# A change to a kernel

A Trainium2 kernel in Tile for eight cores. Each change is traced through the code before it is run; then its result is given, and at the end why.

## The inputs

From the reference program:

~~~python
kernel_name = 'mk_seq_preln_d1_jaxref_r4_da95c1'
_drawn_inputs = setup_float32
def setup_float32(seed: int=0):
    np.random.seed(seed)
    _w = jnp.asarray
    def _L0_attn_setup():
        import jax, jax.numpy as jnp
        import numpy as np
        B, S, D = (4, 512, 256)
        key = jax.random.key(0)
        k1, k2, k3, k4 = jax.random.split(key, 4)
        x = jax.random.normal(k1, (B, S, D), dtype=jnp.float32)
        Qw = jax.random.normal(k2, (D, D), dtype=jnp.float32) / 40
        Kw = jax.random.normal(k3, (D, D), dtype=jnp.float32) / 40
        Vw = jax.random.normal(k4, (D, D), dtype=jnp.float32) / 40
        return {'x': x, 'Qw': Qw, 'Kw': Kw, 'Vw': Vw}
    _L0_attn_in = _L0_attn_setup()
    def _L0_ffn_setup():
        import jax, jax.numpy as jnp
        import numpy as np
        D_IN, D_H, D_OUT = (256, 256, 256)
        D_MOE = 1024
        N_EXPERTS = 8
        TOP_K = 2
        key = jax.random.key(0)
        ks = jax.random.split(key, 10)
        s = lambda d: 1.0 / np.sqrt(d)
        x = jax.random.normal(ks[0], (2, 512, D_IN), dtype=jnp.float32)
        W_in = jax.random.normal(ks[1], (D_IN, D_H), dtype=jnp.float32) * s(D_IN)
        b_in = jnp.zeros((D_H,), jnp.float32)
        W_gate = jax.random.normal(ks[2], (D_H, N_EXPERTS), dtype=jnp.float32) * s(D_H)
        b_gate = jnp.zeros((N_EXPERTS,), jnp.float32)
        W1 = jax.random.normal(ks[3], (N_EXPERTS, D_H, D_MOE), dtype=jnp.float32) * s(D_H)
        b1 = jnp.zeros((N_EXPERTS, D_MOE), jnp.float32)
        W2 = jax.random.normal(ks[4], (N_EXPERTS, D_MOE, D_H), dtype=jnp.float32) * s(D_MOE)
        b2 = jnp.zeros((N_EXPERTS, D_H), jnp.float32)
        W_out = jax.random.normal(ks[5], (D_H, D_OUT), dtype=jnp.float32) * s(D_H)
        b_out = jnp.zeros((D_OUT,), jnp.float32)
        return {'x': x, 'W_in': W_in, 'b_in': b_in, 'W_gate': W_gate, 'b_gate': b_gate, 'W1': W1, 'b1': b1, 'W2': W2, 'b2': b2, 'W_out': W_out, 'b_out': b_out}
    _L0_ffn_in = _L0_ffn_setup()
    _d = {'L0_attn_x': _L0_attn_in['x'], 'L0_attn_Qw': _L0_attn_in['Qw'], 'L0_attn_Kw': _L0_attn_in['Kw'], 'L0_attn_Vw': _L0_attn_in['Vw'], 'L0_ffn_W_in': _L0_ffn_in['W_in'], 'L0_ffn_b_in': _L0_ffn_in['b_in'], 'L0_ffn_W_gate': _L0_ffn_in['W_gate'], 'L0_ffn_b_gate': _L0_ffn_in['b_gate'], 'L0_ffn_W1': _L0_ffn_in['W1'], 'L0_ffn_b1': _L0_ffn_in['b1'], 'L0_ffn_W2': _L0_ffn_in['W2'], 'L0_ffn_b2': _L0_ffn_in['b2'], 'L0_ffn_W_out': _L0_ffn_in['W_out'], 'L0_ffn_b_out': _L0_ffn_in['b_out']}
    _x0 = _d['L0_attn_x']
    _d['L0_attn_x'] = jax.random.normal(jax.random.fold_in(jax.random.key(0), 1), (1, 4096, 256), dtype=_x0.dtype)
    del _x0
    return _d
def setup_float32(seed=0):
    import zlib
    import numpy as np
    out = dict(_drawn_inputs(seed))
    spreads = {'L0_ffn_b_in': (0.0, 0.1),
     'L0_ffn_b_gate': (0.0, 0.1),
     'L0_ffn_b1': (0.0, 0.1),
     'L0_ffn_b2': (0.0, 0.1),
     'L0_ffn_b_out': (0.0, 0.1)}
    factors = {}
    for name, (base, spread) in spreads.items():
        noise = np.random.default_rng([zlib.crc32(name.encode()), seed]).standard_normal(out[name].shape)
        drawn = base * np.exp(spread * noise) if base else spread * noise
        out[name] = jnp.asarray(drawn.astype(out[name].dtype))
    for name, factor in factors.items():
        out[name] = (out[name] * factor).astype(out[name].dtype)
    return out
def setup_inputs():
    return {k: jnp.asarray(v).astype(jnp.bfloat16) for k, v in setup_float32(0).items()}
~~~

## The kernel

This version passes the check below. Parts that the changes do not touch are left out, as marked.

~~~python
import ml_dtypes
import numpy as np
from concourse import bass, mybir
BF = mybir.dt.bfloat16
F32 = mybir.dt.float32
ACT = mybir.ActivationFunctionType
ALU = mybir.AluOpType
AX = mybir.AxisListType
ENG = mybir.EngineType
D = 256
# ... lines 11 to 16 stand in the diff
    for g in gens:
        for _ in g:
            pass
def merge(main, side, lead=0, per=1):
    n = 0
    done = False
    for _ in main:
        n += 1
        if n > lead and not done:
            for _ in range(per):
                if next(side, "end") == "end":
                    done = True
                    break
    for _ in side:
        pass
def kernel(tc, ins, outs):
    nc = tc.nc
    out = outs[0]
    x2d = ins["L0_attn_x"][0]
    k = np.arange(128)[None, :, None]
# ... lines 37 to 42 stand in the diff
        tc.tile_pool(name="const", bufs=1) as cpool,
# ... lines 44 to 49 stand in the diff
        def bank(dt=F32):
            n = 512 if dt == F32 else 1024
            return psp.tile([128, n], dt, tag="bank", name="bank")
        mask = cpool.tile([128, 16], BF, name="mask")
        xo = cpool.tile([128, 4, D], BF, name="xo")
        wq = cpool.tile([128, 2, D], BF, name="wq")
        wk = cpool.tile([128, 2, D], BF, name="wk")
        winT = cpool.tile([128, 2, D], BF, name="winT")
        wv = cpool.tile([128, 2, D], BF, name="wv")
        win = cpool.tile([128, 2, D], BF, name="win")
        wout = cpool.tile([128, 2, D], BF, name="wout")
        wg = cpool.tile([128, 2, NE], BF, name="wg")
        b1r = cpool.tile([64, 128], BF, name="b1r")
        b2 = cpool.tile([NE, D], BF, name="b2")
        bin_c = cpool.tile([128, 2], BF, name="bin_c")
        bin_b = cpool.tile([128, D], BF, name="bin_b")
        bout_b = cpool.tile([128, D], BF, name="bout_b")
        bg_b = cpool.tile([128, NE], BF, name="bg_b")
        xa = [big.tile([128, 4, D + 8], BF, name=f"xa{g}") for g in range(8)]
        xT = [big.tile([128, 2, 512], BF, name=f"xT{g}") for g in range(8)]
        w1 = [big.tile([128, 2, 1024], BF, name=f"w1_{e}") for e in range(NE)]
        w2 = [big.tile([128, 8, D], BF, name=f"w2_{e}") for e in range(NE)]
        def two(ap):
            return ap.rearrange("(c p) n -> p c n", p=128)
        def load_xa(eng, g):
            eng.dma_start(out=xa[g][:, :, 0:D], in_=x2d[512 * g : 512 * (g + 1), :].rearrange("(j p) d -> p j d", p=128))
        def load_xT(g):
            nc.sync.dma_start_transpose(out=xT[g][:], in_=x2d[512 * g : 512 * (g + 1), :])
        nc.scalar.dma_start(out=wk[:], in_=two(ins["L0_attn_Kw"][:, :]))
        nc.scalar.dma_start(out=wq[:], in_=two(ins["L0_attn_Qw"][:, :]))
        nc.sync.dma_start(
            out=xo[:],
            in_=x2d.rearrange("(t p r) d -> p t r d", p=128, r=8)[:, :, bass.ds(pid, 1), :].rearrange("p t r d -> p t (r d)"),
# ... lines 83 to 91 left out
        ident = cpool.tile([128, 128], BF, name="ident")
        identf = cpool.tile([128, 128], F32, name="identf")
        upp = cpool.tile([128, 128], BF, name="upp")
        onesb = cpool.tile([128, 128], BF, name="onesb")
        meanb = cpool.tile([128, 128], BF, name="meanb")
        meanf = cpool.tile([128, 128], F32, name="meanf")
        iot = cpool.tile([128, CAP], BF, name="iot")
        epsc = cpool.tile([128, 1], F32, name="epsc")
        nc.vector.memset(epsc[:], EPS)
        nc.vector.memset(onesb[:], 1.0)
        nc.vector.memset(meanb[:], 1.0 / D)
# ... lines 103 to 108 stand in the diff
            if i:
                nc.gpsimd.memset(t[:, 0 : 16 * i], 0.0)
            pbuf.append(t)
        for g in range(4, 8):
# ... lines 113 to 119 stand in the diff
        nc.sync.dma_start(out=wg[:], in_=two(ins["L0_ffn_W_gate"][:, :]))
        for g in range(4, 8):
            load_xT(g)
        nc.sync.dma_start(out=bin_c[:], in_=ins["L0_ffn_b_in"][:].rearrange("(c p) -> p c", p=128))
        nc.sync.dma_start(out=bin_b[:], in_=ins["L0_ffn_b_in"][:].unsqueeze(0).broadcast_to([128, D]))
        nc.sync.dma_start(out=bg_b[:], in_=ins["L0_ffn_b_gate"][:].unsqueeze(0).broadcast_to([128, NE]))
        nc.sync.dma_start(out=b1r[:], in_=ins["L0_ffn_b1"][:, :].rearrange("e (m p) -> (e m) p", p=128))
        nc.sync.dma_start(out=b2[:], in_=ins["L0_ffn_b2"][:, :])
        for e in range(NE):
            nc.sync.dma_start(out=w1[e][:], in_=two(ins["L0_ffn_W1"][e]))
            nc.sync.dma_start(out=w2[e][:], in_=two(ins["L0_ffn_W2"][e]))
            if e == 2:
                nc.sync.dma_start(out=bout_b[:], in_=ins["L0_ffn_b_out"][:].unsqueeze(0).broadcast_to([128, D]))
                nc.sync.dma_start(out=wout[:], in_=two(ins["L0_ffn_W_out"][:, :]))
        def var256(st, n, pool, tagp):
            dd = pool.tile([128, n], F32, name=tagp + "dd")
            vv = pool.tile([128, n], F32, name=tagp + "vv")
            nc.vector.tensor_tensor(out=dd[:], in0=st[:, :, 1], in1=st[:, :, 4], op=ALU.subtract)
            nc.vector.tensor_tensor(out=vv[:], in0=st[:, :, 2], in1=st[:, :, 5], op=ALU.add)
            nc.vector.tensor_tensor(out=dd[:], in0=dd[:], in1=dd[:], op=ALU.mult)
            nc.vector.scalar_tensor_tensor(out=vv[:], in0=dd[:], scalar=64.0, in1=vv[:], op0=ALU.mult, op1=ALU.add)
# ... lines 141 to 146 stand in the diff
            wkm = cpool.tile([128, 2], F32, name="wkm")
            kp = bank(BF)
            qp = bank(BF)
            for src, ps in ((wk, kp), (wq, qp)):
                for c in range(2):
                    for m in range(2):
                        nc.tensor.transpose(ps[:, m * D + c * 128 : m * D + (c + 1) * 128], src[:, c, m * 128 : (m + 1) * 128], ident[:])
            nc.vector.tensor_reduce(out=wkm[:], in_=kp[:, 0:512].rearrange("p (c n) -> p c n", c=2), axis=AX.X, op=ALU.add)
            nc.scalar.copy(out=wqT[:].rearrange("p c n -> p (c n)"), in_=qp[:, 0:512])
            nc.vector.tensor_scalar(out=wkm[:], in0=wkm[:], scalar1=1.0 / D, scalar2=None, op0=ALU.mult)
            for c in range(2):
                nc.vector.tensor_scalar(out=wkTc[:, c, :], in0=kp[:, c * D : (c + 1) * D], scalar1=wkm[:, c : c + 1], scalar2=1.0 / 16.0, op0=ALU.subtract, op1=ALU.mult)
            aps = bank()
# ... lines 160 to 162 left out
            nc.scalar.copy(out=A[:].rearrange("p c n -> p (c n)"), in_=aps[:])
        def own(h):
            st = work.tile([128, 2, 6], F32, name="sto")
            for i in range(2):
                nc.vector.bn_stats(out=st[:, i, :], in_=xo[:, 2 * h + i, :])
            yield
            vv = var256(st, 2, work, "o")
            me = work.tile([128, 2], F32, name="meo")
            rs = work.tile([128, 2], F32, name="rso")
            nmr = work.tile([128, 2], F32, name="nmr")
            nc.scalar.activation(out=rs[:], in_=vv[:], func=ACT.Ln, bias=epsc[:], scale=1.0 / D)
            nc.vector.tensor_tensor(out=me[:], in0=st[:, :, 1], in1=st[:, :, 4], op=ALU.add)
            nc.scalar.activation(out=rs[:], in_=rs[:], func=ACT.Exp, scale=-0.5)
            yield
            nc.vector.tensor_scalar(out=me[:], in0=me[:], scalar1=0.5, scalar2=None, op0=ALU.mult)
            nc.vector.scalar_tensor_tensor(out=nmr[:], in0=me[:], scalar=-1.0, in1=rs[:], op0=ALU.mult, op1=ALU.mult)
            xn = work.tile([128, 2, D], BF, name="xno")
            nc.vector.tensor_scalar(out=xn[:, 0, :], in0=xo[:, 2 * h, :], scalar1=me[:, 0:1], scalar2=rs[:, 0:1], op0=ALU.subtract, op1=ALU.mult)
            nc.scalar.activation(out=xn[:, 1, :], in_=xo[:, 2 * h + 1, :], func=ACT.Identity, scale=rs[:, 1:2], bias=nmr[:, 1:2])
            xnT = work.tile([128, 2, 256], BF, name="xnoT")
            tps = bank(BF)
            for i in range(2):
                for c in range(2):
                    nc.tensor.transpose(tps[:, c * 256 + i * 128 : c * 256 + (i + 1) * 128], xn[:, i, c * 128 : (c + 1) * 128], ident[:])
            yield
            nc.vector.tensor_copy(out=xnT[:].rearrange("p c n -> p (c n)"), in_=tps[:, 0:512])
            qps = bank()
            for m in range(2):
                for c in range(2):
                    nc.tensor.matmul(qps[:, m * 256 : (m + 1) * 256], lhsT=A[:, c, m * 128 : (m + 1) * 128], rhs=xnT[:, c, :], start=(c == 0), stop=(c == 1))
            yield
            nc.scalar.copy(out=qT[h][:].rearrange("p c n -> p (c n)"), in_=qps[:])
            yield
        opsum = {}
        rs_g = [None] * 8
        lr_g = [None] * 8
        def stats(g):
            st = work.tile([128, 4, 6], F32, name="st")
            for j in range(4):
                nc.vector.bn_stats(out=st[:, j, :], in_=xa[g][:, j, 0:D])
                if j == 1:
                    yield
            yield
            vv = var256(st, 4, work, "s")
            ln = work.tile([128, 4], F32, name="ln")
            rs = cpool.tile([128, 4], F32, name=f"rs{g}")
            lr = cpool.tile([128, 4], F32, name=f"lr{g}")
            rs_g[g] = rs
            lr_g[g] = lr
            nc.scalar.activation(out=ln[:], in_=vv[:], func=ACT.Ln, bias=epsc[:], scale=1.0 / D)
            nc.vector.tensor_scalar(out=lr[:], in0=ln[:], scalar1=-0.5, scalar2=None, op0=ALU.mult)
            nc.scalar.activation(out=rs[:], in_=ln[:], func=ACT.Exp, scale=-0.5)
            nc.scalar.activation(out=xa[g][:, :, D : D + 1], in_=ln[:].unsqueeze(2), func=ACT.Exp, scale=0.5)
            yield
        def attention(h, lag=2):
            nkb = 16 * (h + 1)
            q = []
            def pv(kb, p, off0):
                g, j = divmod(kb, 4)
                for i in range(2):
                    t = 2 * h + i
                    if kb >= 8 * (t + 1):
                        continue
                    if kb == 0:
                        opsum[t] = bank()
                    off = off0[i]
                    nc.tensor.matmul(
                        opsum[t][:, 0 : D + 1],
                        lhsT=p[:, off : off + 128],
                        rhs=xa[g][:, j, 0 : D + 1],
                        start=(kb == 0),
                        stop=(kb == 8 * t + 7),
                    )
            for kb in range(nkb):
                g, j = divmod(kb, 4)
                rk = kb - 16 * h
                sp = bank()
                if rk < 0:
                    lo, n = 0, 256
                    p = work4.tile([128, 256], BF, name="pfull")
                    rel = 0
                    off0 = (0, 128)
                else:
                    lo, n = 16 * rk, 256 - 16 * rk
                    p = pbuf[rk % 8]
                    base = 128 * (rk // 8)
                    rel = lo - base
                    off0 = (0 - base, 128 - base)
                for c in range(2):
                    nc.tensor.matmul(sp[:, 0:n], lhsT=xT[g][:, c, j * 128 : (j + 1) * 128], rhs=qT[h][:, c, lo:256], start=(c == 0), stop=(c == 1))
                nc.scalar.activation(out=p[:, rel : rel + n], in_=sp[:, 0:n], func=ACT.Exp, scale=rs_g[g][:, j : j + 1], bias=lr_g[g][:, j : j + 1])
                if rk >= 0:
                    nc.gpsimd.tensor_tensor(out=p[:, rel : rel + 16], in0=p[:, rel : rel + 16], in1=mask[:], op=ALU.mult)
                q.append((kb, p, off0))
                if len(q) > lag:
                    pv(*q.pop(0))
                yield
            while q:
                pv(*q.pop(0))
                yield
# ... lines 263 to 266 left out
        b1T = cpool.tile([128, 64], F32, name="b1T")
        def prep_weights():
            for src, dst in ((wv, wvc), (win, winc)):
                ps = bank()
                for c in range(2):
                    nc.tensor.matmul(ps[:, 0:D], lhsT=meanb[:], rhs=src[:, c, :], start=(c == 0), stop=(c == 1))
                for c in range(2):
                    nc.vector.tensor_tensor(out=dst[:, c, :], in0=src[:, c, :], in1=ps[:, 0:D], op=ALU.subtract)
                yield
            wgf = cpool.tile([128, 2, NE], F32, name="wgf")
            ps = bank()
            for m in range(2):
                for c in range(2):
                    nc.tensor.matmul(ps[:, m * NE : (m + 1) * NE], lhsT=winT[:, c, m * 128 : (m + 1) * 128], rhs=wg[:, c, :], start=(c == 0), stop=(c == 1))
            nc.vector.tensor_copy(out=wgf[:].rearrange("p c n -> p (c n)"), in_=ps[:, 0 : 2 * NE])
            yield
            ps = bank()
            for c in range(2):
                nc.tensor.matmul(ps[:, 0:NE], lhsT=meanf[:], rhs=wgf[:, c, :], start=(c == 0), stop=(c == 1))
            for c in range(2):
                nc.vector.tensor_tensor(out=wgc[:, c, :], in0=wgf[:, c, :], in1=ps[:, 0:NE], op=ALU.subtract)
            yield
            binr = cpool.tile([128, 2, 128], BF, name="binr")
            for c in range(2):
                nc.gpsimd.tensor_copy(out=binr[:, c, :], in_=bin_c[:, c : c + 1].broadcast_to([128, 128]))
            ps = bank()
            for c in range(2):
                nc.tensor.matmul(ps[:, 0:NE], lhsT=binr[:, c, :], rhs=wg[:, c, :], start=(c == 0), stop=(c == 1))
            nc.vector.tensor_tensor(out=gb[:], in0=ps[:, 0:NE], in1=bg_b[:], op=ALU.add)
            yield
            ps = bank(BF)
            nc.tensor.transpose(ps[:, 0:64], b1r[:], ident[0:64, 0:64])
            nc.vector.tensor_copy(out=b1T[:], in_=ps[:, 0:64])
            yield
# ... lines 301 to 306 stand in the diff
            st = work.tile([128, 2, 6], F32, name="st2")
# ... lines 308 to 313 stand in the diff
                nc.scalar.copy(out=ob[:], in_=opsum[t][:, 0:D])
                nc.vector.reciprocal(out=rden[:, i : i + 1], in_=opsum[t][:, D : D + 1])
                tp = bank(BF)
                for c in range(2):
                    nc.tensor.transpose(tp[:, c * 128 : (c + 1) * 128], ob[:, c * 128 : (c + 1) * 128], ident[:])
                tps.append(tp)
            yield
            yps = []
            for i in range(2):
                oT = work4.tile([128, 2, 128], BF, name="oT")
                nc.vector.tensor_copy(out=oT[:].rearrange("p c n -> p (c n)"), in_=tps[i][:, 0:256])
                yp = bank()
                for c in range(2):
                    nc.tensor.matmul(yp[:, 0:D], lhsT=oT[:, c, :], rhs=wvc[:, c, :], start=(c == 0), stop=(c == 1))
                yps.append(yp)
            yield
            xps = []
            for i in range(2):
                t = 2 * h + i
                nc.vector.scalar_tensor_tensor(out=x2[:, t, :], in0=yps[i][:, 0:D], scalar=rden[:, i : i + 1], in1=xo[:, t, :], op0=ALU.mult, op1=ALU.add)
                xp = bank()
                for c in range(2):
                    nc.tensor.transpose(xp[:, c * 128 : (c + 1) * 128], x2[:, t, c * 128 : (c + 1) * 128], identf[:])
                xps.append(xp)
            yield
            for i in range(2):
                t = 2 * h + i
                nc.vector.bn_stats(out=st[:, i, :], in_=x2[:, t, :])
                nc.scalar.copy(out=x2Tf[:, i].rearrange("p c n -> p (c n)"), in_=xps[i][:, 0:256])
            vv = var256(st, 2, work, "p")
            rs = work.tile([128, 2], F32, name="rs2")
            nc.scalar.activation(out=rs[:], in_=vv[:], func=ACT.Ln, bias=epsc[:], scale=1.0 / D)
            nc.scalar.activation(out=rs[:], in_=rs[:], func=ACT.Exp, scale=-0.5)
            yield
            lp = bank()
            for i in range(2):
                for c in range(2):
                    nc.tensor.matmul(lp[:, i * NE : (i + 1) * NE], lhsT=x2Tf[:, i, c, :], rhs=wgc[:, c, :], start=(c == 0), stop=(c == 1))
            nc.gpsimd.tensor_copy(out=x2Tb[:], in_=x2Tf[:])
            for i in range(2):
                nc.vector.scalar_tensor_tensor(out=lg[:, i, :], in0=lp[:, i * NE : (i + 1) * NE], scalar=rs[:, i : i + 1], in1=gb[:], op0=ALU.mult, op1=ALU.add)
            yield
            m8 = work.tile([128, 2, NE], F32, name="m8")
            ex = work.tile([128, 2, NE], F32, name="ex")
            sel = work.tile([128, 2, NE], BF, name="sel")
            for i in range(2):
                nc.vector.max(out=m8[:, i, :], in_=lg[:, i, :])
            for i in range(2):
                nc.vector.tensor_scalar(out=sel[:, i, :], in0=lg[:, i, :], scalar1=m8[:, i, 1:2], scalar2=None, op0=ALU.is_ge)
            for i in range(2):
                nc.vector.tensor_scalar(out=ex[:, i, :], in0=lg[:, i, :], scalar1=m8[:, i, 0:1], scalar2=None, op0=ALU.subtract)
            nc.scalar.activation(out=ex[:], in_=ex[:], func=ACT.Exp)
            pp = bank()
# ... lines 367 to 377 stand in the diff
                nc.gpsimd.tensor_copy(out=PK[:, i, 0:512].rearrange("p (e s) -> p e s", e=NE), in_=P[:, i, :, 0:64])
                nc.gpsimd.tensor_copy(out=PK[:, i, 512:768].rearrange("p (e s) -> p e s", e=NE), in_=P[:, i, :, 64:96])
                tp = bank()
                for c in range(2):
                    nc.tensor.matmul(tp[:, 0:D], lhsT=x2Tb[:, i, c, :], rhs=winc[:, c, :], start=(c == 0), stop=(c == 1))
                nc.vector.scalar_tensor_tensor(out=tt[:, 2 * h + i, :], in0=tp[:, 0:D], scalar=rs[:, i : i + 1], in1=bin_b[:], op0=ALU.mult, op1=ALU.add)
                yield
            tg = work.tile([128, 2, NE * CAP], BF, name="tg")
            nn = 4 * CAP
            for g in range(2):
                for c in range(2):
                    ps = bank()
                    for i in range(2):
                        nc.tensor.matmul(
                            ps[:, 0:nn],
                            lhsT=tt[:, 2 * h + i, c * 128 : (c + 1) * 128],
                            rhs=P[:, i, 4 * g : 4 * g + 4, :].rearrange("p e s -> p (e s)"),
                            start=(i == 0),
                            stop=(i == 1),
                        )
                    if c == 0:
                        nc.vector.tensor_copy(out=tg[:, c, g * nn : (g + 1) * nn], in_=ps[:, 0:nn])
                    else:
                        nc.scalar.copy(out=tg[:, c, g * nn : (g + 1) * nn], in_=ps[:, 0:nn])
                yield
            routed[h] = [tg]
            nc.vector.tensor_tensor(out=ex[:], in0=ex[:], in1=sel[:], op=ALU.mult)
# ... lines 405 to 411 stand in the diff
            for i in range(2):
                ps = bank(BF)
                for kk in range(6):
                    nc.tensor.transpose(ps[:, kk * 128 : (kk + 1) * 128], PK[:, i, kk * 128 : (kk + 1) * 128], ident[:])
                if i == 0:
                    nc.vector.tensor_copy(out=G[:, :, i, :], in_=ps[:, 0:768].rearrange("p (e s) -> p e s", e=6))
                else:
                    nc.scalar.copy(out=G[:, :, i, :], in_=ps[:, 0:768].rearrange("p (e s) -> p e s", e=6))
                yield
            gp = bank(BF)
            for i in range(2):
                nc.tensor.transpose(gp[0:NE, i * 128 : (i + 1) * 128], gate[:, i, :], ident[:])
            gT = work.tile([NE, 256], BF, name="gT")
            nc.vector.tensor_copy(out=gT[:], in_=gp[0:NE, 0:256])
            sp = bank()
            for kk in range(6):
                for i in range(2):
                    nc.tensor.matmul(sp[:, kk * NE : (kk + 1) * NE], lhsT=PK[:, i, kk * 128 : (kk + 1) * 128], rhs=gate[:, i, :], start=(i == 0), stop=(i == 1))
            gs = work.tile([128, 6], F32, name="gs")
            for kk in range(6):
                w = 64 if kk < 4 else 32
                e0 = 2 * kk if kk < 4 else 4 * (kk - 4)
                for j in range(128 // w):
                    nc.vector.tensor_copy(out=gs[j * w : (j + 1) * w, kk : kk + 1], in_=sp[j * w : (j + 1) * w, kk * NE + e0 + j : kk * NE + e0 + j + 1])
                if kk == 3:
# ... lines 437 to 443 stand in the diff
            mo = []
            hts = {}
            def s1(e):
                hT = work4.tile([128, 8, CAP], BF, name=f"hT{e % 2}")
                hts[e] = hT
                for half in range(2):
                    hp = bank()
                    for mm in range(4):
                        m = half * 4 + mm
                        for c in range(2):
                            nc.tensor.matmul(
                                hp[:, mm * CAP : (mm + 1) * CAP],
                                lhsT=w1[e][:, c, m * 128 : (m + 1) * 128],
                                rhs=tg[:, c, e * CAP : (e + 1) * CAP],
# ... lines 458 to 460 left out
                    for mm in range(4):
                        m = half * 4 + mm
                        bcol = b1T[:, e * 8 + m : e * 8 + m + 1]
                        if half == 0:
                            nc.scalar.activation(out=hT[:, m, :], in_=hp[:, mm * CAP : (mm + 1) * CAP], func=ACT.Relu, bias=bcol)
                        else:
                            nc.vector.tensor_scalar(out=hT[:, m, :], in0=hp[:, mm * CAP : (mm + 1) * CAP], scalar1=bcol, scalar2=0.0, op0=ALU.add, op1=ALU.max)
            def start_mo():
                gT = routed[h][2]
                mo.append(bank())
                for c in range(2):
                    nc.tensor.matmul(mo[0][:, c * 256 : (c + 1) * 256], lhsT=b2[:, c * 128 : (c + 1) * 128], rhs=gT[:], start=(c == 0), stop=False, skip_group_check=True)
            def evac(kk, ep):
                gs = routed[h][1]
                eb = work4.tile([128, D], BF, name="eb")
# ... lines 476 to 491 left out
            def s2main(pr):
                ep = bank()
# ... lines 494 to 498 left out
            def s2rem(qd):
                ep = bank()
# ... lines 501 to 542 left out
            mT = work.tile([128, 2, 256], BF, name="mT")
            nc.vector.tensor_copy(out=mT[:, 0, :], in_=mo[0][:, 0:256])
            nc.scalar.copy(out=mT[:, 1, :], in_=mo[0][:, 256:512])
            for i in range(2):
                t = 2 * h + i
                nc.gpsimd.tensor_tensor(out=x2[:, t, :], in0=x2[:, t, :], in1=bout_b[:], op=ALU.add)
            yield
            for i in range(2):
                t = 2 * h + i
                yp = bank()
                for c in range(2):
                    nc.tensor.matmul(yp[:, 0:D], lhsT=mT[:, c, i * 128 : (i + 1) * 128], rhs=wout[:, c, :], start=(c == 0), stop=(c == 1))
# ... lines 555 to 560 stand in the diff
                    every[h][:].rearrange("p r i d -> p r (i d)"),
                    mine[h][:].rearrange("p i d -> p (i d)"),
                    remote_sem=recv,
                    repeat="R p f -> S p R f",
                )
                cc.wait_inc(recv, inc, acquire=[every[h][:]])
            for i in range(2):
                t = 2 * h + i
                nc.sync.dma_start(
                    out=out[0, 1024 * t : 1024 * (t + 1), :].rearrange("(p r) d -> p r d", r=8),
                    in_=every[h][:, :, i, :],
                )
        def chained(*gs):
            for g in gs:
                yield from g
        make_A()
        o0 = own(0)
        s0 = stats(0)
        next(o0)
        next(s0)
        next(o0)
        next(s0)
# ... lines 583 to 596 stand in the diff
~~~

## The check

Each version is built for the chip and then run in the instruction-level simulator with its race detector on. The run must end, and the outputs must be finite and agree with the reference within bounds. A version can fail by a data race, a semaphore race, a deadlock, NaN or inf, wrong values, a read of memory that it has not written, or a refusal by the build. The simulator fills memory that was never written with NaN and refuses most reads of bytes that still belong to an earlier tile. Tile gives a tile its slot at its first write; tiles of one tag take their slots in the order in which the code first writes them, while other ready work may be reordered; a deadlock over slots is found when the kernel is built.

## Change 1, to the kernel above

~~~diff
--- before.py
+++ after.py
@@ -11,6 +11,8 @@
 NE = 8
 CAP = 96
 EPS = 1e-5
+LIMIT = 96
+SAFE = 60.0
 def input_shard_spec():
     return {}
 def run(*gens):
@@ -37,6 +39,8 @@
     q = np.arange(16)[None, None, :]
     r = np.arange(8)[:, None, None]
     mk_d = nc.inline_tensor((k <= 8 * q + r).astype(ml_dtypes.bfloat16), name="const_mask")
+    qi = 8 * np.arange(512).reshape(4, 128).T[None] + np.arange(8)[:, None, None]
+    qi_d = nc.inline_tensor(qi.astype(np.float32), name="const_qidx")
     nc.scalar.preload_act_table_set("natural_log_exp_and_others")
     pid = nc.sync.partition_id()
     with (
@@ -44,6 +48,7 @@
         tc.tile_pool(name="big", bufs=1) as big,
         tc.tile_pool(name="work", bufs=2) as work,
         tc.tile_pool(name="work4", bufs=4) as work4,
+        tc.tile_pool(name="slowp", bufs=1) as slowp,
         tc.tile_pool(name="ps", bufs=8, space=bass.MemoryType.PSUM) as psp,
         tc.manual_schedule(engines={ENG.PE, ENG.Activation, ENG.DVE, ENG.Pool, ENG.SP}),
     ):
@@ -103,6 +108,8 @@
         nc.vector.memset(meanf[:], 1.0 / D)
         nc.gpsimd.affine_select(out=ident[:], in_=onesb[:], pattern=[[-1, 128]], compare_op=ALU.is_equal, fill=0.0, base=0, channel_multiplier=1)
         nc.gpsimd.dma_start(out=mask[:], in_=mk_d[bass.ds(nc.gpsimd.partition_id(), 1), :, :].rearrange("r k q -> (r k) q"))
+        qidx = cpool.tile([128, 4], F32, name="qidx")
+        nc.gpsimd.dma_start(out=qidx[:], in_=qi_d[bass.ds(nc.gpsimd.partition_id(), 1), :, :].rearrange("r p t -> (r p) t"))
         pbuf = []
         for i in range(8):
             t = big.tile([128, 256], BF, name=f"pb{i}")
@@ -113,7 +120,13 @@
             load_xa(nc.gpsimd, g)
         nc.gpsimd.affine_select(out=upp[:], in_=onesb[:], pattern=[[1, 128]], compare_op=ALU.is_gt, fill=0.0, base=0, channel_multiplier=-1)
         nc.gpsimd.iota(iot[:], pattern=[[1, CAP]], base=1, channel_multiplier=0, allow_small_or_imprecise_dtypes=True)
+        if LIMIT < CAP:
+            nc.gpsimd.memset(iot[:, LIMIT:], 999.0)
         nc.gpsimd.tensor_copy(out=identf[:], in_=ident[:])
+        iow = cpool.tile([128, 32], F32, name="iow")
+        nc.gpsimd.iota(iow[:], pattern=[[1, 32]], base=1, channel_multiplier=0, allow_small_or_imprecise_dtypes=True)
+        thr = cpool.tile([128, 6], F32, name="thr")
+        nc.gpsimd.iota(thr[:], pattern=[[32, 6]], base=LIMIT, channel_multiplier=0, allow_small_or_imprecise_dtypes=True)
         nc.sync.dma_start(out=wv[:], in_=two(ins["L0_attn_Vw"][:, :]))
         nc.sync.dma_start_transpose(out=winT[:], in_=ins["L0_ffn_W_in"][:, :])
         nc.sync.dma_start(out=win[:], in_=two(ins["L0_ffn_W_in"][:, :]))
@@ -141,6 +154,95 @@
             return vv
         A = cpool.tile([128, 2, D], BF, name="A")
         qT = [cpool.tile([128, 2, 256], BF, name=f"qT{h}") for h in range(2)]
+        qmax = cpool.tile([128, 2], F32, name="qmax")
+        bad = cpool.tile([128, 1], mybir.dt.int32, name="bad")
+        oslow = cpool.tile([128, 4, D + 1], F32, name="oslow")
+        def bound(h):
+            sq = work.tile([128, 2, 256], BF, name="sq")
+            nc.gpsimd.tensor_tensor(out=sq[:], in0=qT[h][:], in1=qT[h][:], op=ALU.mult)
+            yield
+            yield
+            ps = bank()
+            for c in range(2):
+                nc.tensor.matmul(ps[:, 0:256], lhsT=onesb[:], rhs=sq[:, c, :], start=(c == 0), stop=(c == 1))
+            nc.vector.tensor_reduce(out=qmax[:, h : h + 1], in_=ps[:, 0:256], axis=AX.X, op=ALU.max)
+            yield
+        def flag_bad():
+            qm = work.tile([128, 1], F32, name="qm")
+            nc.vector.tensor_reduce(out=qm[:], in_=qmax[:], axis=AX.X, op=ALU.max)
+            nc.vector.tensor_scalar(out=bad[:], in0=qm[:], scalar1=(SAFE / 16.0) ** 2, scalar2=0.0, op0=ALU.is_le, op1=ALU.is_equal)
+            yield
+            yield
+        def slow_attention():
+            sa = slowp.tile([128, 2048], F32, tag="sa", name="sa")
+            sb = slowp.tile([128, 4096], BF, tag="sb", name="sb")
+            kio = sa[:, 0:512]
+            s = sa[:, 512:1024]
+            xk = sb[:, 0:1024].rearrange("p (j d) -> p j d", j=4)
+            xn = sb[:, 1024:2052].rearrange("p (j d) -> p j d", j=4)
+            xnT = sb[:, 2064:3088].rearrange("p (c n) -> p c n", c=2)
+            pe = sb[:, 0:512]
+            pT = sb[:, 512:1024]
+            qg = slowp.tile([128, 4], F32, name="qg")
+            mrun = slowp.tile([128, 4], F32, name="mrun")
+            nc.gpsimd.iota(kio, pattern=[[1, 512]], base=0, channel_multiplier=0, allow_small_or_imprecise_dtypes=True)
+            nc.vector.tensor_copy(out=qg[:], in_=qidx[:])
+            nc.vector.memset(mrun[:], -1e30)
+            nc.vector.memset(oslow[:], 0.0)
+            with tc.For_i(0, 4096, 512) as k0:
+                nc.sync.dma_start(out=xk, in_=x2d[bass.ds(k0, 512), :].rearrange("(j p) d -> p j d", p=128))
+                st = slowp.tile([128, 4, 6], F32, name="sts")
+                for j in range(4):
+                    nc.vector.bn_stats(out=st[:, j, :], in_=xk[:, j, :])
+                vv = var256(st, 4, slowp, "sl")
+                rs = slowp.tile([128, 4], F32, name="rss")
+                me = slowp.tile([128, 4], F32, name="mes")
+                nc.scalar.activation(out=rs[:], in_=vv[:], func=ACT.Ln, bias=epsc[:], scale=1.0 / D)
+                nc.scalar.activation(out=rs[:], in_=rs[:], func=ACT.Exp, scale=-0.5)
+                nc.vector.tensor_tensor(out=me[:], in0=st[:, :, 1], in1=st[:, :, 4], op=ALU.add)
+                nc.vector.tensor_scalar(out=me[:], in0=me[:], scalar1=0.5, scalar2=None, op0=ALU.mult)
+                nc.vector.memset(xn[:, :, D : D + 1], 1.0)
+                for j in range(4):
+                    nc.vector.tensor_scalar(out=xn[:, j, 0:D], in0=xk[:, j, :], scalar1=me[:, j : j + 1], scalar2=rs[:, j : j + 1], op0=ALU.subtract, op1=ALU.mult)
+                tp = bank(BF)
+                for c in range(2):
+                    for j in range(4):
+                        nc.tensor.transpose(tp[:, c * 512 + j * 128 : c * 512 + (j + 1) * 128], xn[:, j, c * 128 : (c + 1) * 128], ident[:])
+                nc.vector.tensor_copy(out=sb[:, 2064:3088], in_=tp[:])
+                for t in range(4):
+                    sp = bank()
+                    for c in range(2):
+                        nc.tensor.matmul(sp[:], lhsT=qT[t // 2][:, c, (t % 2) * 128 : (t % 2 + 1) * 128], rhs=xnT[:, c, :], start=(c == 0), stop=(c == 1))
+                    nc.vector.tensor_scalar(out=s, in0=kio, scalar1=qg[:, t : t + 1], scalar2=-1e30, op0=ALU.is_gt, op1=ALU.mult)
+                    nc.vector.tensor_tensor(out=s, in0=s, in1=sp[:], op=ALU.add)
+                    mn = slowp.tile([128, 1], F32, name="mn")
+                    cr = slowp.tile([128, 1], F32, name="cr")
+                    nc.vector.tensor_reduce(out=mn[:], in_=s, axis=AX.X, op=ALU.max)
+                    nc.vector.tensor_tensor(out=mn[:], in0=mn[:], in1=mrun[:, t : t + 1], op=ALU.max)
+                    nc.vector.tensor_tensor(out=cr[:], in0=mrun[:, t : t + 1], in1=mn[:], op=ALU.subtract)
+                    nc.vector.tensor_copy(out=mrun[:, t : t + 1], in_=mn[:])
+                    nc.scalar.activation(out=cr[:], in_=cr[:], func=ACT.Exp)
+                    nc.vector.tensor_scalar(out=s, in0=s, scalar1=mn[:], scalar2=None, op0=ALU.subtract)
+                    nc.scalar.activation(out=pe, in_=s, func=ACT.Exp)
+                    pp = bank(BF)
+                    for j in range(4):
+                        nc.tensor.transpose(pp[:, j * 128 : (j + 1) * 128], pe[:, j * 128 : (j + 1) * 128], ident[:])
+                    nc.vector.tensor_copy(out=pT, in_=pp[:, 0:512])
+                    op = bank()
+                    for j in range(4):
+                        nc.tensor.matmul(op[:, 0 : D + 1], lhsT=pT[:, j * 128 : (j + 1) * 128], rhs=xn[:, j, :], start=(j == 0), stop=(j == 3))
+                    nc.vector.scalar_tensor_tensor(out=oslow[:, t, :], in0=oslow[:, t, :], scalar=cr[:], in1=op[:, 0 : D + 1], op0=ALU.mult, op1=ALU.add)
+                nc.vector.tensor_scalar(out=qg[:], in0=qg[:], scalar1=-512.0, scalar2=None, op0=ALU.add)
+        ALLE = (ENG.PE, ENG.Activation, ENG.DVE, ENG.Pool, ENG.SP)
+        def guard_softmax():
+            r = nc.values_load(bad[0:1, 0:1], engines=ALLE, min_val=0, max_val=1)
+            with tc.If(r != 0):
+                slow_attention()
+        def guard_merge(h):
+            r = nc.vector.value_load(bad[0:1, 0:1], min_val=0, max_val=1)
+            with tc.If(r != 0):
+                for i in range(2):
+                    nc.vector.tensor_copy(out=opsum[2 * h + i][:, 0 : D + 1], in_=oslow[:, 2 * h + i, :])
         def make_A():
             wqT = cpool.tile([128, 2, D], BF, name="wqT")
             wkTc = cpool.tile([128, 2, D], BF, name="wkTc")
@@ -301,6 +403,10 @@
         x2 = cpool.tile([128, 4, D], F32, name="x2")
         tt = cpool.tile([128, 4, D], BF, name="tt")
         routed = {}
+        posk = cpool.tile([128, 4, NE], F32, name="posk")
+        gatek = cpool.tile([128, 4, NE], BF, name="gatek")
+        nmax = cpool.tile([128, 2], F32, name="nmax")
+        nwin = cpool.tile([128, 1], mybir.dt.int32, name="nwin")
         def chain(h):
             x2Tf = work.tile([128, 2, 2, 128], F32, name="x2Tf")
             x2Tb = work.tile([128, 2, 2, 128], BF, name="x2Tb")
@@ -308,6 +414,7 @@
             lg = work.tile([128, 2, NE], F32, name="lg")
             rden = work.tile([128, 2], F32, name="rden")
             tps = []
+            guard_merge(h)
             for i in range(2):
                 t = 2 * h + i
                 ob = work4.tile([128, D], BF, name="ob")
@@ -367,11 +474,14 @@
             nc.tensor.matmul(pp[:, 0:NE], lhsT=upp[:], rhs=sel[:, 0, :], start=True, stop=True)
             nc.tensor.matmul(pp[:, NE : 2 * NE], lhsT=onesb[:], rhs=sel[:, 0, :], start=True, stop=False)
             nc.tensor.matmul(pp[:, NE : 2 * NE], lhsT=upp[:], rhs=sel[:, 1, :], start=False, stop=True)
-            yield
-            pos = work.tile([128, 2, NE], F32, name="pos")
-            nc.vector.scalar_tensor_tensor(out=pos[:], in0=pp[:, 0 : 2 * NE].rearrange("p (i e) -> p i e", i=2), scalar=1.0, in1=sel[:], op0=ALU.add, op1=ALU.mult)
-            P = work.tile([128, 2, NE, CAP], BF, name="P")
-            PK = work.tile([128, 2, NE * CAP], BF, name="PK")
+            for i in range(2):
+                nc.tensor.matmul(pp[:, 2 * NE : 3 * NE], lhsT=onesb[:], rhs=sel[:, i, :], start=(i == 0), stop=(i == 1))
+            yield
+            pos = posk[:, 2 * h : 2 * h + 2, :]
+            nc.vector.scalar_tensor_tensor(out=pos, in0=pp[:, 0 : 2 * NE].rearrange("p (i e) -> p i e", i=2), scalar=1.0, in1=sel[:], op0=ALU.add, op1=ALU.mult)
+            nc.vector.tensor_reduce(out=nmax[:, h : h + 1], in_=pp[:, 2 * NE : 3 * NE], axis=AX.X, op=ALU.max)
+            P = slowp.tile([128, 2, NE, CAP], BF, name="P")
+            PK = slowp.tile([128, 2, NE * CAP], BF, name="PK")
             for i in range(2):
                 for e in range(NE):
                     nc.vector.tensor_scalar(out=P[:, i, e, :], in0=iot[:], scalar1=pos[:, i, e : e + 1], scalar2=None, op0=ALU.is_equal)
@@ -405,7 +515,7 @@
             den = work.tile([128, 2], F32, name="den")
             nc.vector.tensor_reduce(out=den[:], in_=ex[:], axis=AX.X, op=ALU.add)
             nc.vector.reciprocal(out=den[:], in_=den[:])
-            gate = work.tile([128, 2, NE], BF, name="gate")
+            gate = gatek[:, 2 * h : 2 * h + 2, :]
             for i in range(2):
                 nc.vector.tensor_scalar(out=gate[:, i, :], in0=ex[:, i, :], scalar1=den[:, i : i + 1], scalar2=None, op0=ALU.mult)
             G = work.tile([128, 6, 2, 128], BF, name="G")
@@ -437,7 +547,90 @@
                     yield
             routed[h] = [tg, gs, gT, G]
             yield
-        every = [big.tile([128, 8, 2, D], BF, name=f"every{h}") for h in range(2)]
+        def overflow():
+            r = nc.values_load(nwin[0:1, 0:1], engines=ALLE, min_val=0, max_val=6)
+            with tc.If(r != 0):
+                posw = slowp.tile([128, 4, NE], F32, name="posw")
+                nc.vector.tensor_scalar(out=posw[:], in0=posk[:], scalar1=float(-LIMIT), scalar2=None, op0=ALU.add)
+                with tc.For_i(0, r, 1):
+                    sa = slowp.tile([128, 4096], BF, tag="sa", name="sa")
+                    sb = slowp.tile([128, 4096], BF, tag="sb", name="sb")
+                    P2 = sa[:, 2048:3072].rearrange("p (t e s) -> p t e s", t=4, e=NE)
+                    P2g = sa[:, 0:2048].rearrange("p (t e h s) -> p t e h s", t=4, e=NE, h=2)
+                    tgw = sa[:, 3072:4096].rearrange("p (c e h s) -> p c e h s", c=2, e=NE, h=2)
+                    G2 = sb[:, 0:2048].rearrange("p (k t s) -> p k t s", k=4, t=4)
+                    mw = sb[:, 2048:3072].rearrange("p (c n) -> p c n", c=2)
+                    hTw = [sb[:, 3072 + 512 * j : 3584 + 512 * j].rearrange("p (m s) -> p m s", m=8) for j in range(2)]
+                    nc.gpsimd.memset(sa[:, 0:2048], 0.0)
+                    for t in range(4):
+                        nc.vector.tensor_tensor(
+                            out=P2[:, t],
+                            in0=posw[:, t, :].unsqueeze(2).broadcast_to([128, NE, 32]),
+                            in1=iow[:].unsqueeze(1).broadcast_to([128, NE, 32]),
+                            op=ALU.is_equal,
+                        )
+                    for t in range(4):
+                        nc.vector.tensor_tensor(
+                            out=P2g[:, t, :, t // 2, :],
+                            in0=P2[:, t],
+                            in1=gatek[:, t, :].unsqueeze(2).broadcast_to([128, NE, 32]),
+                            op=ALU.mult,
+                        )
+                    for h in range(2):
+                        for c in range(2):
+                            ps = bank()
+                            for i in range(2):
+                                nc.tensor.matmul(ps[:, 0:256], lhsT=tt[:, 2 * h + i, c * 128 : (c + 1) * 128], rhs=P2[:, 2 * h + i].rearrange("p e s -> p (e s)"), start=(i == 0), stop=(i == 1))
+                            if c == 0:
+                                nc.vector.tensor_copy(out=tgw[:, c, :, h, :], in_=ps[:, 0:256].rearrange("p (e s) -> p e s", e=NE))
+                            else:
+                                nc.scalar.copy(out=tgw[:, c, :, h, :], in_=ps[:, 0:256].rearrange("p (e s) -> p e s", e=NE))
+                    for pr in range(4):
+                        ps = bank(BF)
+                        for t in range(4):
+                            nc.tensor.transpose(ps[:, t * 128 : (t + 1) * 128], P2g[:, t, 2 * pr : 2 * pr + 2].rearrange("p e h s -> p (e h s)"), ident[:])
+                        nc.scalar.copy(out=G2[:, pr].rearrange("p t s -> p (t s)"), in_=ps[:, 0:512])
+                    moc = [bank(), bank()]
+                    for pr in range(4):
+                        hs = []
+                        for j in range(2):
+                            e = 2 * pr + j
+                            hp = bank()
+                            for m in range(8):
+                                for c in range(2):
+                                    nc.tensor.matmul(hp[:, m * 64 : (m + 1) * 64], lhsT=w1[e][:, c, m * 128 : (m + 1) * 128], rhs=tgw[:, c, e].rearrange("p h s -> p (h s)"), start=(c == 0), stop=(c == 1))
+                            hT = hTw[j]
+                            nc.vector.tensor_tensor(out=hT, in0=hp[:].rearrange("p (m s) -> p m s", m=8), in1=b1T[:, 8 * e : 8 * e + 8].unsqueeze(2).broadcast_to([128, 8, 64]), op=ALU.add)
+                            nc.scalar.activation(out=hT, in_=hT, func=ACT.Relu)
+                            hs.append(hT)
+                        ep = bank()
+                        for m in range(8):
+                            for j in range(2):
+                                nc.tensor.matmul(ep[64 * j : 64 * j + 64, 0:D], lhsT=hs[j][:, m, :], rhs=w2[2 * pr + j][:, m, :], start=(m == 0), stop=(m == 7))
+                        eb = work4.tile([128, D], BF, name="eb")
+                        nc.scalar.copy(out=eb[:], in_=ep[:, 0:D])
+                        for c in range(2):
+                            nc.tensor.matmul(moc[c][:], lhsT=eb[:, c * 128 : (c + 1) * 128], rhs=G2[:, pr].rearrange("p t s -> p (t s)"), start=(pr == 0), stop=(pr == 3))
+                    nc.vector.tensor_copy(out=mw[:, 0, :], in_=moc[0][:])
+                    nc.scalar.copy(out=mw[:, 1, :], in_=moc[1][:])
+                    for t in range(4):
+                        yp = bank()
+                        for c in range(2):
+                            nc.tensor.matmul(yp[:, 0:D], lhsT=mw[:, c, t * 128 : (t + 1) * 128], rhs=wout[:, c, :], start=(c == 0), stop=(c == 1))
+                        nc.vector.tensor_tensor(out=x2[:, t, :], in0=yp[:, 0:D], in1=x2[:, t, :], op=ALU.add)
+                    nc.vector.tensor_scalar(out=posw[:], in0=posw[:], scalar1=-32.0, scalar2=None, op0=ALU.add)
+        def count_windows():
+            nm = work.tile([128, 1], F32, name="nm")
+            cw = work.tile([128, 6], F32, name="cw")
+            cs = work.tile([128, 1], F32, name="cs")
+            nc.vector.tensor_reduce(out=nm[:], in_=nmax[:], axis=AX.X, op=ALU.max)
+            nc.vector.tensor_scalar(out=cw[:], in0=thr[:], scalar1=nm[:], scalar2=None, op0=ALU.is_lt)
+            nc.vector.tensor_reduce(out=cs[:], in_=cw[:], axis=AX.X, op=ALU.add)
+            nc.vector.tensor_copy(out=nwin[:], in_=cs[:])
+            yield
+            overflow()
+            yield
+        every = [None, None]
         mine = [big.tile([128, 2, D], BF, name=f"mine{h}") for h in range(2)]
         def experts(h):
             tg = routed[h][0]
@@ -555,6 +748,7 @@
                 nc.vector.tensor_tensor(out=mine[h][:, i, :], in0=yp[:, 0:D], in1=x2[:, t, :], op=ALU.add)
             yield
         def gather(h):
+            every[h] = slowp.tile([128, 8, 2, D], BF, tag="sa" if h == 0 else "sb", name=f"every{h}")
             with tc.collective(replica_groups=[list(range(8))], shared_outs=[every[h][:]], sems=1) as cc:
                 (recv,) = cc.sems
                 inc = cc.remote_dma_broadcast_einops(
@@ -583,14 +777,15 @@
         next(o0)
         next(s0)
         run(o0)
-        merge(attention(0), chained(stats(1), stats(2), stats(3), own(1)), lead=0, per=1)
+        merge(attention(0), chained(stats(1), own(1), stats(2), bound(0), stats(3), bound(1), flag_bad()), lead=0, per=2)
+        guard_softmax()
         merge(
             attention(1),
             chained(stats(4), prep_weights(), chain(0), stats(5), stats(6), stats(7)),
             lead=0,
             per=2,
         )
-        merge(experts(0), chain(1), lead=0, per=1)
+        merge(experts(0), chained(chain(1), count_windows()), lead=0, per=1)
         gather(0)
         run(experts(1))
         gather(1)
~~~

### Trace

1. Hunks in order.
- Constants LIMIT=96, SAFE=60.
- DRAM constant qi_d; pool slowp (bufs=1).
- qidx by a Pool DMA; iow and thr by iota; a skipped memset of iot.
- qmax, bad, oslow; bound, flag_bad, slow_attention, guard_softmax, guard_merge.
- posk, gatek, nmax, nwin; guard_merge at the head of chain.
- A third group in pp; pos and gate become views; P and PK move to slowp.
- overflow, count_windows; every[h] moves to tags sa and sb.
- New merge orders.

2. Constants. `8 * np.arange(512).reshape(4, 128).T[None]` is (1,128,4); adding (8,1,1) gives (8,128,4), entry 8(128t+p)+r. xo takes row 1024t+8p+r, which is the same index. The sliced row has 128x4 elements, as qidx has. thr holds 96,128,...,256. `if LIMIT < CAP` is 96<96, so iot keeps its values.

3. First merge. Is `rs_g[g]` set before attention(0) reads it, now that own(1) precedes stats(2) and bound(0) precedes stats(3)? Yields are stats 3, own 5, bound 3, flag_bad 2. Two side steps follow each main yield, so 8 are done before kb=4, 16 before kb=8 and all 22 before kb=12. stats(1) sets its tiles at step 3, stats(2) at 11, stats(3) at 17. All are in time. qT[0] is finished by `run(o0)`; qT[1] finishes at step 8, ahead of bound(1). Whatever remains of the side is drained by `for _ in side`.

4. bound and the flag. sq is computed on Pool from SBUF to SBUF, legal there. The matmul with onesb sums q squared over both c into 256 columns of one bank, and the DVE reduces them; both qmax columns are written before flag_bad. The test is qm <= 14.06, then ==0, so bad is 0 when safe. Weights are drawn /40: q has deviation about 0.4, times Wk gives about 0.16, and 1/16 gives 0.01; the squared norm is about 0.03. bad is therefore 0 and slow_attention is built but not executed.

5. guard_softmax. All five engines load bad. Can that lock SP, whose DMAs feed the values behind bad? Every `nc.sync.dma_start` for inputs outside the guarded body stands earlier in program order, so SP has issued them before it waits. The same holds for Pool's loads. Open banks are opsum[0] and opsum[1]; the body needs tp, sp, pp and op, each read before the next need, so 8 slots suffice.

6. slow_attention's operands must still be legal. sb views: xk 0:1024, xn 1024:2052 (4x257), xnT 2064:3088, all inside 4096. pe and pT overlay xk, but xk's last reader, the tensor_scalar into xn, comes first on the DVE, and both are views of one tile, so Tile sees the overlap. The transposes are bf16 into bf16 banks. Each DVE instruction has at most one PSUM tensor input (sp, or op), as the Trainium skill requires of PSUM. sp takes 512 fp32, exactly one bank.

7. guard_merge reads bad on the DVE and, if set, overwrites opsum[2h+i]. When chain(h) runs, has PE finished the sums? Both the guarded copy and `nc.scalar.copy(out=ob[:]` access opsum, and Tile places waits on the tracked writer. chain(0) follows the whole of attention(0); chain(1) follows attention(1). oslow is read only when bad is set, the case in which it was written.

8. pp's third group. Columns 16:24 start with start=True after the two earlier groups have ended. The start clears bits over the whole bank but not data, per the skill's PSUM rules, and nothing accumulates into 0:16 afterwards. onesb times sel[0], plus onesb times sel[1], is the count over 256 tokens. pos and nmax both read pp on the DVE.

9. P and PK with one slot. chain(1) first writes P during experts(0). chain(0)'s readers of P are the PK copies and the tg matmuls; PK's are the transposes and the sp matmuls. All of them were emitted before the second merge ended, and `routed[h] = [tg, gs, gT, G]` keeps neither. The new occupant waits for readers already in the queues, so there is no cycle. posk and gatek are split by h, and columns 2h:2h+2 do not overlap.

10. count_windows. The side is chained, so chain(1) has filled nmax column 1 first. With 256 tokens and two choices over 8 experts the mean is 64. If no count passes 96, cs=0 and overflow is skipped; otherwise the previously dropped positions are added from slots 97 upward, since posw=pos-96 is matched against iow 1..32.

11. overflow's build. sa is cut 0:2048 P2g, 2048:3072 P2, 3072:4096 tgw; sb 0:2048, 2048:3072, then two of 512. Sizes: P2 4x8x32=1024, P2g 2048, tgw 2x8x2x32=1024, G2 4x4x128=2048, hT 8x64=512. All fit. ep halves start at partitions 0 and 64, different quadrants, so interleaved starts do not clear one another. moc holds two banks; with mo and a possible open ep of experts(0), the transient ones still fit in 8. The inputs of the DVE instructions with a broadcast are SBUF, except hp, one PSUM operand. Were the loop to run, its x2 update would have to precede mine[0]; experts' yields are partly left out, so that order cannot be counted here.

12. every. The tag order sa is slow_attention, overflow, gather(0); sb likewise, gather(1). Each is 8192 B: 2048 fp32, 4096 bf16, 8x2x256 bf16. Can a peer write every[0] while this core still uses sa? The tile is named in `shared_outs`, and the collective's ready signal is what peers wait for; the slot's earlier users precede it as tracked accesses. every[0] and every[1] have different tags, so the output DMA of one does not hold up the other.

13. Space in bytes, each tile rounded to 32. const 31808 (new 4640), taking the left-out wvc, winc, wgc and gb as 2144. big: 16896+16384+65536+4096+2048=104960. work: 14848x2=29696. work4: 5120x4=20480. slowp: 16384+6144+480=23008. The total is 209952 against about 212,800. The old version by the same sum is 208800, so growth is 1152 B and about 2,900 B remain; tiles in left-out lines could only use that remainder.

14. Weighing: no certain fault appears in the printed lines. The conditional bodies are probably not entered, and their operands are legal. The riskiest new access is the remote write into every[0] over sa's slot, closed by `shared_outs=[every[h][:]]` together with slot tracking. Residual risk lies in how control flow combines with manual scheduling at build, and in the thin space margin. The forecast is a pass.

Verdict before the run: it passes the check (chance of passing: 73 in 100).

### Result

The version deadlocked.

~~~text
concourse.bass_interp.DeadlockException: Deadlock detected!
Tile bank_612 (needed by I-568, BassTileConditionalBlock from kernel.py::239) is waiting for a slot of tag 'bank' (without tag= or offset=, a tile's tag is its name) of pool 'ps' (bufs=8); only 2 of that tag's slots are held (by bank_382, bank_384), but this control-flow block can't start until as many are free as its body uses.
If the tiles on a line above must be live at the same time, raise bufs= for their tag or give some of them another tag.
Core 0, ins I-729, InstMatmult from kernel.py::354 deadlocked waiting for instruction I-568, BassTileConditionalBlock from kernel.py::239 to start in instruction I-729
Core 0, ins I-729, InstMatmult from kernel.py::354 deadlocked waiting for instruction I-721, InstMatmult from kernel.py::233 to start in instruction I-729
Core 0, ins I-730, InstMatmult from kernel.py::354 deadlocked waiting for instruction I-721, InstMatmult from kernel.py::233 to start in instruction I-730
Core 0, ins I-730, InstMatmult from kernel.py::354 deadlocked waiting for instruction I-729, InstMatmult from kernel.py::354 to start in instruction I-730
Core 0, ins I-731, InstActivation from kernel.py::355 deadlocked waiting for instruction I-730, InstMatmult from kernel.py::354 to complete in instruction I-731
Core 0, ins I-731, InstActivation from kernel.py::355 deadlocked waiting for instruction I-568, BassTileConditionalBlock from kernel.py::239 to start in instruction I-731
Core 0, ins I-731, InstActivation from kernel.py::355 deadlocked waiting for instruction I-721, InstMatmult from kernel.py::233 to start in instruction I-731
Core 0, ins I-733, InstBNStats from kernel.py::304 deadlocked waiting for instruction I-568, BassTileConditionalBlock from kernel.py::239 to start in instruction I-733
Core 0, ins I-734, InstBNStats from kernel.py::304 deadlocked waiting for instruction I-733, InstBNStats from kernel.py::304 to start in instruction I-734
[cut]
~~~

## Trying a fix

I-568, line 239, is the `tc.If` in `guard_softmax`. As the message puts it, this control-flow block can't start until as many `bank` slots are free as its body uses. `slow_attention` requests one `tp` and four each of `sp`, `pp`, `op`: 13 tiles over 8 slots. Step 5 counted overlapping lifetimes instead. The two held slots are `opsum[0]` and `opsum[1]`, freed only by `chain(0)`, which follows the block. Line 233 is the body's `op` matmul; lines 354 and 355 are `attention(1)`, line 304 its `stats`; all wait behind I-568. The message is cut. A repair must keep the slot demand of I-568's body within what is free. Reordering cannot, since the guard must precede `chain(0)`. `overflow` has the same slip: 26 banks and four `eb` tiles beside, likely, an open `mo`.

~~~diff
--- before.py
+++ after.py
@@ -206,4 +206,7 @@
                     nc.vector.tensor_scalar(out=xn[:, j, 0:D], in0=xk[:, j, :], scalar1=me[:, j : j + 1], scalar2=rs[:, j : j + 1], op0=ALU.subtract, op1=ALU.mult)
                 tp = bank(BF)
+                sp = bank()
+                pp = bank(BF)
+                op = bank()
                 for c in range(2):
                     for j in range(4):
@@ -211,5 +214,4 @@
                 nc.vector.tensor_copy(out=sb[:, 2064:3088], in_=tp[:])
                 for t in range(4):
-                    sp = bank()
                     for c in range(2):
                         nc.tensor.matmul(sp[:], lhsT=qT[t // 2][:, c, (t % 2) * 128 : (t % 2 + 1) * 128], rhs=xnT[:, c, :], start=(c == 0), stop=(c == 1))
@@ -225,9 +227,7 @@
                     nc.vector.tensor_scalar(out=s, in0=s, scalar1=mn[:], scalar2=None, op0=ALU.subtract)
                     nc.scalar.activation(out=pe, in_=s, func=ACT.Exp)
-                    pp = bank(BF)
                     for j in range(4):
                         nc.tensor.transpose(pp[:, j * 128 : (j + 1) * 128], pe[:, j * 128 : (j + 1) * 128], ident[:])
                     nc.vector.tensor_copy(out=pT, in_=pp[:, 0:512])
-                    op = bank()
                     for j in range(4):
                         nc.tensor.matmul(op[:, 0 : D + 1], lhsT=pT[:, j * 128 : (j + 1) * 128], rhs=xn[:, j, :], start=(j == 0), stop=(j == 3))
@@ -577,7 +577,9 @@
                             op=ALU.mult,
                         )
+                    pf = bank()
+                    pbf = bank(BF)
                     for h in range(2):
                         for c in range(2):
-                            ps = bank()
+                            ps = pf
                             for i in range(2):
                                 nc.tensor.matmul(ps[:, 0:256], lhsT=tt[:, 2 * h + i, c * 128 : (c + 1) * 128], rhs=P2[:, 2 * h + i].rearrange("p e s -> p (e s)"), start=(i == 0), stop=(i == 1))
@@ -587,5 +589,5 @@
                                 nc.scalar.copy(out=tgw[:, c, :, h, :], in_=ps[:, 0:256].rearrange("p (e s) -> p e s", e=NE))
                     for pr in range(4):
-                        ps = bank(BF)
+                        ps = pbf
                         for t in range(4):
                             nc.tensor.transpose(ps[:, t * 128 : (t + 1) * 128], P2g[:, t, 2 * pr : 2 * pr + 2].rearrange("p e h s -> p (e h s)"), ident[:])
@@ -596,5 +598,5 @@
                         for j in range(2):
                             e = 2 * pr + j
-                            hp = bank()
+                            hp = pf
                             for m in range(8):
                                 for c in range(2):
@@ -604,10 +606,10 @@
                             nc.scalar.activation(out=hT, in_=hT, func=ACT.Relu)
                             hs.append(hT)
-                        ep = bank()
+                        ep = pf
                         for m in range(8):
                             for j in range(2):
                                 nc.tensor.matmul(ep[64 * j : 64 * j + 64, 0:D], lhsT=hs[j][:, m, :], rhs=w2[2 * pr + j][:, m, :], start=(m == 0), stop=(m == 7))
-                        eb = work4.tile([128, D], BF, name="eb")
-                        nc.scalar.copy(out=eb[:], in_=ep[:, 0:D])
+                        eb = sa[:, 0:D]
+                        nc.scalar.copy(out=eb, in_=ep[:, 0:D])
                         for c in range(2):
                             nc.tensor.matmul(moc[c][:], lhsT=eb[:, c * 128 : (c + 1) * 128], rhs=G2[:, pr].rearrange("p t s -> p (t s)"), start=(pr == 0), stop=(pr == 3))
@@ -615,5 +617,5 @@
                     nc.scalar.copy(out=mw[:, 1, :], in_=moc[1][:])
                     for t in range(4):
-                        yp = bank()
+                        yp = pf
                         for c in range(2):
                             nc.tensor.matmul(yp[:, 0:D], lhsT=mw[:, c, t * 128 : (t + 1) * 128], rhs=wout[:, c, :], start=(c == 0), stop=(c == 1))
~~~

`slow_attention` now names 4 bank tiles against 6 free slots, so I-568 can start. `overflow` names 4 (`pf`, `pbf`, two `moc`), leaving 4 for `experts(0)`. Its `eb` lies over the dead `P2g`, so SBUF does not grow. Reused banks are ordered by tracked reads before each overwrite. Remaining risks are left-out lines of `experts` holding more than 4 banks at that point, and a later fault in the control flow or space that the deadlock hid. Chance of passing: 77 in 100.

The patched version passed the check.

The pass confirms that four named banks let the `guard_softmax` block start. No run tested the `overflow` hunks alone, and the patched version was not run on a chip. It cures the fault, giving up bank rotation inside both bodies. "Reordering cannot" is too strong: `own(1)`, `bound` and `flag_bad` read nothing of `attention(0)`, so the guard could stand before its sums; that would be enough only if the body's demand is capped at 8, since its 13 tiles exceed all the slots. Whether `overflow` updates `x2` before `mine[0]` remains to be settled.

## Why change 1 failed

The deciding rule comes from the message: a control-flow block "can't start until as many are free as its body uses". Outside such a block each `bank()` tile waits only for its own slot, and slots come free one at a time while other work proceeds. That protected the kernel before the change, whose printed lines hold no `tc.If`. Whether the body's demand counts as 13 or is capped at 8 is not printed; either exceeds six.

On a chip. The build stops while the instructions are being ordered, so no program exists and nothing reaches a chip.

The trace in hindsight. Step 5 went wrong: "the body needs tp, sp, pp and op, each read before the next need, so 8 slots suffice." It carried the straight-line rule, where a released slot is taken again while work proceeds, into a `tc.If` body. An If is scheduled as one discrete unit, so its slots must be available when it starts. The step had already noted `opsum[0]` and `opsum[1]` as open across the block; setting the body's `bank()` calls against the slots left, and looking for the readers of both sums, would have shown the risk.

Step 11 repeats the assumption: "the transient ones still fit in 8". It never counted the calls in `overflow`, made while `mo` may be live. Step 14 then named the remote write into `every[0]` as the riskiest access, and left control flow as unspecific residual risk.

Step 11 also raised the order of the `x2` update and `mine[0]`. The patched version leaves that order as it was, and a run that skips the body does not test it.

Step 13 has a slip that did not decide the outcome. By its own rounding the change adds 4640 + 23008 + 2304 bytes and removes 16384 + 12480, a growth of 1088 bytes and not 1152, so the old sum is 208864. The new total and the about 2,900 bytes left stand.

To carry over. When an If or loop that makes pool tiles is placed while other tiles of that tag stay live past it, count every tile its unrolled body makes against the slots left free at its start, without relying on reuse inside the body.
